# A change to a kernel

A Trainium2 kernel in raw Bass. Each change is traced through the code before it is run; then its result is given, and at the end why.

## The inputs

From the reference program:

~~~python
kernel_name = 'mk_prb_d1_jaxref_r2_944f6e'
~~~

The reference program's inputs, by name, type and shape:

~~~text
L0_attn_u: float32 [4, 4096, 512]
L0_attn_W_in: float32 [2288, 512]
L0_attn_dt_bias: float32 [32]
L0_attn_B_bias: float32 [32, 64]
L0_attn_C_bias: float32 [32, 64]
L0_attn_Bn_w: float32 [64]
L0_attn_Cn_w: float32 [64]
L0_attn_D: float32 [32]
L0_attn_W_out: float32 [512, 1024]
L0_ffn_Win: float32 [512, 64]
L0_ffn_bin_: float32 [64]
L0_ffn_W1: float32 [64, 16]
L0_ffn_b1: float32 [64, 16]
L0_ffn_W2: float32 [64, 16]
L0_ffn_b2: float32 [64]
L0_ffn_Wout: float32 [64, 512]
L0_ffn_bout: float32 [512]
~~~

## The kernel

This version passes the check below. Parts that the changes do not touch are left out, as marked.

~~~python
from contextlib import ExitStack
import numpy as np
import concourse.bass as bass
from concourse import mybir
F32, F32R, F16, I32 = mybir.dt.float32, mybir.dt.float32r, mybir.dt.float16, mybir.dt.int32
ALU = mybir.AluOpType
ACT = mybir.ActivationFunctionType
AX_X = mybir.AxisListType.X
RMAX = bass.bass_isa.ReduceOp.max
P = 128
NB, T = 4, 128
TOK = NB * T
DM, KD = 512, 4
NH, HD, DS = 32, 32, 64
DI = NH * HD
HG = 4
NG = NH // HG
NS = NG - 1
NS_DVE = 4
ROPE = 16
MID, INNER = 64, 16
HIDDEN_UPTO = (1, 3, 5, 7, 9, 11, 12, INNER)
NF = DS + 2 * ROPE + 1
WCOLS = 2 * DI + 3 * P
C_DTA, C_BC, C_FFN = 2 * DI, 2 * DI + P, 2 * DI + 2 * P
A_FLOOR, EPS = 1e-4, 1e-5
XN_SCALE, W_SCALE = 256.0, 4096.0
MAGIC = 1.5 * 2.0**23
TWO_PI_HI, TWO_PI_LO = 6.28125, 2 * np.pi - 6.28125
SIN_MAX = 3.1415925
A_LEAST = 1e-18
PC = {}
# ... lines 33 to 36 left out
N_PCOLS = sum(n for _, n in PC.values())
CC = {}
# ... lines 39 to 41 left out
N_CONST = sum(n for _, n in CC.values())
N_KEEP = CC["selcos"][0]
def hidden_units(g):
    return range(HIDDEN_UPTO[g - 1] if g else 0, HIDDEN_UPTO[g])
# ... lines 46 to 67 left out
    def __init__(self, sem, events, unit=1):
        self.sem, self.events, self.unit = sem, events, unit
    def at(self, it, k):
        return it * (self.events * self.unit) + k * self.unit
def mixer(nc, u, w_in, w_out, w_ffn, pcols, bout, mh_bias, consts, out, n_iter):
    with ExitStack() as ctx:
        def sb(name, shape, dt=F32):
            return ctx.enter_context(nc.sbuf_tensor(name, shape, dt))
        def sb_both(name, shape):
            with nc.sbuf_tensor(name + "_r", shape, F32R) as rounded:
                pass
            return sb(name, shape), rounded
        def sem(name):
            return ctx.enter_context(nc.semaphore(name))
        counts = []
        def count(name, events, unit=1):
            c = Count(sem(name), events, unit)
            counts.append(c)
            return c
        w_hi = sb("w_hi", [P, KD, WCOLS], F16)
        w_lo = sb("w_lo", [P, KD, WCOLS], F16)
        wo, wo_r = sb_both("wo", [P, NG, DM])
        wo_hi = sb("wo_hi", [P, NS, DM], F32R)
        wf, wf_r = sb_both("wf", [P, DM])
        wf_hi = sb("wf_hi", [P, DM], F32R)
        cst = sb("cst", [P, N_KEEP])
        sel_r = sb("sel_r", [P, 2, P], F32R)
        pc = sb("pc", [P, N_PCOLS])
        bout_bc = sb("bout_bc", [P, DM])
# ... lines 97 to 116 left out
        feat = sb("feat", [P, TOK])
# ... lines 118 to 120 left out
        acc = sb("acc", [P, TOK // 2])
        arena, arena_r = sb_both("arena", [P, 24 * TOK])
        y_lo = arena_r[:, 0:8 * TOK].rearrange("p (g t) -> p g t", g=NG)
        y = arena[:, 0:8 * TOK].rearrange("p (g t) -> p g t", g=NG)
        bh = arena[:, 8 * TOK:12 * TOK].rearrange("p (s q t) -> p s q t", s=2, q=2)
        ch = arena[:, 12 * TOK:16 * TOK].rearrange("p (s q t) -> p s q t", s=2, q=2)
        y_hi = [arena_r[:, k * TOK:(k + 1) * TOK] for k in (20, 21, 10, 11, 14, 15, 22)]
        lt = arena[:, 16 * TOK:20 * TOK]
        decay = lt.rearrange("p (u j b q t) -> p u j b q t", u=2, j=2, b=2, q=2)
        xs = arena[:, 20 * TOK:24 * TOK].rearrange("p (s i b c) -> p s i b c", s=2, i=2, b=NB)
        x_t = sb("x_t", [P, 2, TOK])
        sig = sb("sig", [P, TOK])
        gate, gate_r = sb_both("gate", [P, 2, TOK])
        ecum = sb("ecum", [P, 2, TOK])
        yc = sb("yc", [P, TOK])
        dx = sb("dx", [P, TOK])
        fs = sb("fs", [NF, NB, P])
        state = sb("state", [P, NH // 2, NB, HD])
        res = sb("res", [P, 2, DM])
        rms_a, rms_b = yc, sig
        xb, lg = xn[0:64, 0, :], xn[0:64, 1, :]
        th, kr, kk = xn[64:96, 0, :], xn[64:96, 1, :], xn[64:96, 2, :]
        tr2, gg = xn[0:NH, 2, :], xn[0:NH, 3, :]
        dt_, av, cum, wd = (lt[0:NH, i * TOK:(i + 1) * TOK] for i in range(4))
        banks = [ctx.enter_context(nc.psum_tensor(f"bank{i}", [P, TOK], F32)) for i in range(8)]
# ... lines 146 to 148 left out
        def col(name, i=0, rows=slice(0, P)):
            a, _ = PC[name]
            return pc[rows, a + i:a + i + 1]
        def const(name, rows=slice(0, P)):
            a, n = CC[name]
            return cst[rows, a:a + n] if a < N_KEEP else bshare[rows, a - N_KEEP:a - N_KEEP + n]
        ds_col = scales[:, 0:1]
        w_scale = scales[:, 12:13]
        nds_col = scales[:, 1:2]
        wds_col = scales[:, 2:3]
        trig_r = arena_r[:, 23 * TOK:24 * TOK]
        acc_r = gate_r[:, 1, :].rearrange("p (s c) -> p s c", s=2)
        loaded, ind_ready, st_zero = sem("loaded"), sem("ind_ready"), sem("st_zero")
        stage_in = [sem(f"stage_in{k}") for k in range(KD)]
        absmax_done, allmax_done, scale_done = sem("absmax_done"), sem("allmax_done"), sem("scale_done")
        hi_done, lo_done, mh_done = sem("hi_done"), sem("lo_done"), sem("mh_done")
        wo_hi_done, wo_lo_done = sem("wo_hi_done"), sem("wo_lo_done")
# ... lines 166 to 172 left out
        dt_ok, decay_rate, ea_ok, a_ok, lna_ok = count("dt_ok", 2), count("decay_rate", 1), count("ea_ok", 1), count("a_ok", 2), count("lna_ok", 1)
        cum_ok, cum_hi, cum_lo = count("cum_ok", NB), count("cum_hi", 2), count("cum_lo", 1)
        wd_ok, we_ok, gdt_ok, hm_ok, hm_mm, gw_ok = count("wd_ok", 1), count("we_ok", 1), count("gdt_ok", 1), count("hm_ok", 1), count("hm_mm", 1), count("gw_ok", 1)
        dend_ok, dend_mm, dec_ok = count("dend_ok", NB), count("dend_mm", 1), count("dec_ok", 2)
        sq_ok, ms_mm, ms_ln, rms_ok, bcn_ok = count("sq_ok", 1), count("ms_mm", 1), count("ms_ln", 1), count("rms_ok", 1), count("bcn_ok", 1)
        cos_mm, sin_mm, cos_ok, sinx_ok = count("cos_mm", 1), count("sin_mm", 1), count("cos_ok", 1), count("sinx_ok", 1)
        base_ok, share, top_ok, ft_mm, ft_ok = count("base_ok", 2), count("share", 7), count("top_ok", 1), count("ft_mm", 1), count("ft_ok", 1)
        s_ok, relu_ok, acc_ok = count("s_ok", 2), count("relu_ok", INNER), count("acc_ok", INNER)
        x_mm, z_mm, xt_ok, tr_mm, xs_ok = count("x_mm", NG), count("z_mm", NG), count("xt_ok", NG), count("tr_mm", NG), count("xs_ok", 2 * NG)
        sig_ok, gate_ok = count("sig_ok", 3 * NG), count("gate_ok", NG)
        h1_ok, h2_ok = count("h1_ok", 4 * NG), count("h2_ok", 4 * NG)
        diff_mm, cb_mm, exp_ok, mask_ok, s_mul = count("diff_mm", 2 * NG), count("cb_mm", 2 * NG), count("exp_ok", 2 * NG), count("mask_ok", 2 * NG), count("s_mul", 2 * NG)
        pool_step, dve_step, sp_step = sem("pool_step"), sem("dve_step"), sem("sp_step")
        y_mm, t1_ok, yc_ok = count("y_mm", 2 * NG), count("t1_ok", 2 * NG), count("yc_ok", 2 * NG)
        e_mm, e_ok = count("e_mm", NG), count("e_ok", NG)
        dx_ok, ysum_ok, y_ok = count("dx_ok", NG), count("ysum_ok", NG), count("y_ok", NG)
        f_mm, fs_ok, h_mm, faded, state_ok = count("f_mm", NG), count("fs_ok", NG), count("h_mm", NG), count("faded", NG), count("state_ok", NG)
        acc_hi, acc_lo = count("acc_hi", 2), count("acc_lo", 2)
        y_hi_ok, y_lo_dve, y_lo_pool = count("y_hi_ok", NS), count("y_lo_dve", NS_DVE), count("y_lo_pool", NS - NS_DVE)
        out_mm, res_ok, out_ok = count("out_mm", NB), count("res_ok", NB), count("out_ok", NB)
        res_in = [count(f"res_in{i}", 2, 16) for i in range(2)]
        stored = [count(f"stored{i}", 2, 16) for i in range(2)]
        def loop(eng, main, tail):
            tail(0, False, True)
            if n_iter > 1:
                with eng.Fori(1, n_iter) as it:
                    main(it, True)
                    tail(it, True, True)
            main(n_iter, False)
            tail(n_iter, True, False)
# ... lines 203 to 209 left out
        def _(sp):
# ... lines 211 to 216 left out
            sp.dma_start(pc[:, :], pcols).then_inc(loaded, 16)
            sp.dma_start(bout_bc[:, :], bout.broadcast_to([P, DM])).then_inc(loaded, 16)
            sp.dma_start(mh[DS:DS + ROPE, :, :], mh_bias[0:1].broadcast_to([ROPE, NH, DS])).then_inc(loaded, 16)
            sp.dma_start(mh[DS + ROPE:NF, :, :], mh_bias[1:2].broadcast_to([ROPE + 1, NH, DS])).then_inc(loaded, 16)
            sp.dma_start(mh[0:DS, :, :], mh_bias[1:2].broadcast_to([DS, NH, DS])).then_inc(loaded, 16)
            sp.dma_start(wo[:, :, :], w_out.rearrange("(k p) n -> p k n", p=P)).then_inc(loaded, 16)
            sp.dma_start(wf[:, :], w_ffn).then_inc(loaded, 16)
            def load_u(n):
# ... lines 225 to 234 left out
                sp.dma_start(xn[:, :, :], u_chunk[n - 1]).then_inc(u_in.sem, 16)
            def main(it, pre):
                if pre:
                    load_u(it + 1)
                for b in range(2):
                    sp.wait_ge(stored[b].sem, stored[b].at(it, 0))
                    sp.sem_inc(sp_step, 1)
                    sp.dma_start(res[:, b, :], u_chunk[it - 1, :, b, :]).then_inc(res_in[b].sem, 16)
            def tail(it, outs, pre):
                if not outs:
                    load_u(1)
                    return
                for b in range(NB):
                    sp.wait_ge(out_ok.sem, out_ok.at(it, b + 1))
                    sp.sem_inc(sp_step, 1)
                    sp.dma_start(out_chunk[it - 1, :, b, :], res[:, b % 2, :]).then_inc(stored[b % 2].sem, 16)
                    if b < 2:
                        sp.wait_ge(stored[b].sem, stored[b].at(it, 1))
                        sp.sem_inc(sp_step, 1)
                        sp.dma_start(res[:, b, :], u_chunk[it - 1, :, b + 2, :]).then_inc(res_in[b].sem, 16)
# ... lines 255 to 259 left out
        def _(pool):
            pool.wait_ge(absmax_done, KD)
            pool.wait_ge(scale_done, 1)
            nc.gpsimd.partition_all_reduce(scales[:, 9:10], scales[:, 8:9], P, RMAX).then_inc(allmax_done, 1)
            nc.gpsimd.memset(state[:, :, :, :], 0.0).then_inc(st_zero, 1)
            pool.wait_ge(loaded, 16 * n_loads)
            nc.gpsimd.tensor_tensor(mh[:, :, :], mh[:, :, :], const("mmask", slice(0, NF)).unsqueeze(1).broadcast_to([NF, NH, DS]),
                                    ALU.mult).then_inc(mh_done, 1)
            pool.wait_ge(mh_done, 1)
            nc.gpsimd.tensor_tensor(mh[:, :, :], mh[:, :, :], const("mone", slice(0, NF)).unsqueeze(1).broadcast_to([NF, NH, DS]),
                                    ALU.add).then_inc(mh_done, 1)
            pool.wait_ge(wo_hi_done, 2)
            nc.gpsimd.tensor_tensor(wo_r[:, 0:NS, :], wo[:, 0:NS, :], wo_hi[:, :, :].bitcast(F32),
                                    ALU.subtract).then_inc(wo_lo_done, 1)
            nc.gpsimd.tensor_tensor(wf_r[:, :], wf[:, :], wf_hi[:, :].bitcast(F32), ALU.subtract).then_inc(wo_lo_done, 1)
            def mask(it, n):
                pool.wait_ge(exp_ok.sem, exp_ok.at(it, n))
                pool.sem_inc(pool_step, 1)
                v = decay[:, (n - 1) % 2].rearrange("p j b q t -> p (j b q) t")
                nc.gpsimd.affine_select(out=v, in_=v, compare_op=ALU.is_ge, fill=0.0, base=0,
                                        pattern=[[0, 8], [1, T]], channel_multiplier=-1).then_inc(mask_ok.sem, 1)
            def finish(it, g):
                pool.wait_ge(xt_ok.sem, xt_ok.at(it, g + 1))
                pool.wait_ge(y_ok.sem, y_ok.at(it, g))
                pool.sem_inc(pool_step, 1)
                nc.gpsimd.tensor_scalar(dx[:, :], x_t[:, g % 2, :], col("D", g), None, ALU.mult).then_inc(dx_ok.sem, 1)
                pool.wait_ge(dx_ok.sem, dx_ok.at(it, g + 1))
                pool.wait_ge(yc_ok.sem, yc_ok.at(it, 2 * g + 2))
                nc.gpsimd.tensor_tensor(dx[:, :], dx[:, :], yc[:, :], ALU.add).then_inc(ysum_ok.sem, 1)
                pool.wait_ge(ysum_ok.sem, ysum_ok.at(it, g + 1))
                pool.wait_ge(gate_ok.sem, gate_ok.at(it, g + 1))
                pool.wait_ge(out_mm.sem, out_mm.at(it, 0))
                nc.gpsimd.tensor_tensor(y[:, g, :], dx[:, :], gate[:, g % 2, :], ALU.mult).then_inc(y_ok.sem, 1)
            def main(it, pre):
                for g in range(NG):
                    if g:
                        finish(it, g - 1)
                    mask(it, 2 * g + 2)
                    if g + 1 < NG:
                        mask(it, 2 * g + 3)
                    pool.wait_ge(y_mm.sem, y_mm.at(it, 2 * g + 2))
                    pool.wait_ge(dec_ok.sem, dec_ok.at(it, 2))
                    pool.wait_ge(state_ok.sem, state_ok.at(it, g + 1 - NG))
                    s = state[:, 2 * g:2 * g + 2]
                    d = dec[:, :, 2 * g:2 * g + 2].rearrange("p b q -> p q b").unsqueeze(3).broadcast_to([P, 2, NB, HD])
                    nc.gpsimd.tensor_tensor(s, s, d, ALU.mult).then_inc(faded.sem, 1)
                finish(it, NG - 1)
            def tail(it, outs, pre):
                if not outs:
                    pool.wait_ge(st_zero, 1)
                else:
                    for k in range(NS_DVE, NS):
                        pool.wait_ge(y_hi_ok.sem, y_hi_ok.at(it, k + 1))
                        nc.gpsimd.tensor_tensor(y_lo[:, k, :], y[:, k, :], y_hi[k].bitcast(F32),
                                                ALU.subtract).then_inc(y_lo_pool.sem, 1)
                    for b in range(NB):
                        pool.wait_ge(res_in[b % 2].sem, res_in[b % 2].at(it, b // 2 + 1))
                        nc.gpsimd.tensor_tensor(res[:, b % 2, :], res[:, b % 2, :], bout_bc[:, :], ALU.add).then_inc(res_ok.sem, 1)
                if pre:
                    mask(it + 1, 1)
            pool.wait_ge(loaded, 16 * n_loads)
            loop(pool, main, tail)
        @block.scalar
        def _(act):
            nc.scalar.preload_act_table_set("natural_log_exp_and_others")
            act.wait_ge(scale_done, 4)
            for k in range(KD):
                act.wait_ge(stage_in[k], 16)
                nc.scalar.activation(w_hi[:, k, :], stage[k], ACT.Copy, scale=w_scale).then_inc(hi_done, 1)
            act.wait_ge(loaded, 16 * n_loads)
            nc.scalar.activation(wo_hi[:, :, :], wo[:, 0:NS, :], ACT.Copy).then_inc(wo_hi_done, 1)
            nc.scalar.activation(wf_hi[:, :], wf[:, :], ACT.Copy).then_inc(wo_hi_done, 1)
            def norm(n):
                act.wait_ge(bn2.sem, bn2.at(n, NB))
                nc.scalar.activation(nt[:, 0, :], mv[:, :, 1], ACT.Ln, bias=col("eps")).then_inc(var_ln.sem, 1)
                act.wait_ge(var_ln.sem, var_ln.at(n, 1))
                act.wait_ge(normed.sem, normed.at(n - 1, NB))
                nc.scalar.activation(nt[:, 1, :], nt[:, 0, :], ACT.Exp, scale=-0.5).then_inc(rstd0.sem, 1)
# ... lines 338 to 347 left out
                                                     ACT.Exp, bias=gw[:, 2 * i + b, h:h + 1])
                e.then_inc(exp_ok.sem, 1)
            def x_out(it, g):
                act.wait_ge(x_mm.sem, x_mm.at(it, g + 1))
                act.wait_ge(dx_ok.sem, dx_ok.at(it, g - 1))
                act.wait_ge(tr_mm.sem, tr_mm.at(it, g - 1))
                nc.scalar.activation(x_t[:, g % 2, :], gp0[:, :], ACT.Copy, scale=ds_col).then_inc(xt_ok.sem, 1)
            def sigmoid(it, g):
                act.wait_ge(z_mm.sem, z_mm.at(it, g + 1))
                act.wait_ge(gate_ok.sem, gate_ok.at(it, g))
                nc.scalar.activation(sig[:, :], gp1[:, :], ACT.Exp, scale=nds_col).then_inc(sig_ok.sem, 1)
                act.wait_ge(sig_ok.sem, sig_ok.at(it, 3 * g + 1))
                nc.scalar.activation(sig[:, :], sig[:, :], ACT.Ln, bias=1.0).then_inc(sig_ok.sem, 1)
                act.wait_ge(sig_ok.sem, sig_ok.at(it, 3 * g + 2))
                nc.scalar.activation(sig[:, :], sig[:, :], ACT.Exp, scale=-1.0).then_inc(sig_ok.sem, 1)
            def e_out(it, g):
                act.wait_ge(e_mm.sem, e_mm.at(it, g + 1))
                act.wait_ge(yc_ok.sem, yc_ok.at(it, 2 * g - 2))
                nc.scalar.activation(ecum[:, g % 2, :], cA[:, :], ACT.Exp).then_inc(e_ok.sem, 1)
            def hidden(it, j):
                act.wait_ge(s_ok.sem, s_ok.at(it, 2))
                act.wait_ge(acc_ok.sem, acc_ok.at(it, j - 1))
                nc.scalar.activation(relu[:, j % 2, :], s_mid[:, :], ACT.Relu, bias=col("b1", j),
                                     scale=col("W1", j)).then_inc(relu_ok.sem, 1)
            def high_y(it, blocks):
                for k in blocks:
                    act.wait_ge(y_ok.sem, y_ok.at(it, k + 1))
                    nc.scalar.activation(y_hi[k], y[:, k, :], ACT.Copy).then_inc(y_hi_ok.sem, 1)
            def high_acc(it):
                act.wait_ge(acc_ok.sem, acc_ok.at(it, INNER))
                act.wait_ge(y_ok.sem, y_ok.at(it, NG))
                for h in range(2):
                    r = slice(MID * h, MID * h + MID)
                    nc.scalar.activation(acc_r[r, h, :], acc[r, :], ACT.Copy).then_inc(acc_hi.sem, 1)
            def high_half(n, k):
                act.wait_ge(z_mm.sem, z_mm.at(n, 0))
                act.wait_ge(xt_mm.sem, xt_mm.at(n, k + 1))
                nc.scalar.activation(x_hi[:, k, :], xt_bank[k][:, :], ACT.Copy).then_inc(hi_ok.sem, 1)
            def main(it, pre):
                for g in range(NG):
                    exp_diff(it, 2 * g + 2)
# ... lines 389 to 401 left out
                    act.wait_ge(f_mm.sem, f_mm.at(it, g + 1))
                    act.wait_ge(h_mm.sem, h_mm.at(it, g))
                    nc.scalar.activation(fs[:, :, :], gp0[0:NF, :].rearrange("p (b c) -> p b c", b=NB),
                                         ACT.Copy).then_inc(fs_ok.sem, 1)
            def tail(it, outs, pre):
                n = it + 1
                if outs:
                    act.wait_ge(f_mm.sem, f_mm.at(it, NG))
                    high_y(it, range(NS_DVE))
                    if not pre:
                        high_y(it, range(NS_DVE, NS))
                        high_acc(it)
                if not pre:
                    return
                if not outs:
                    norm(n)
                    for k in range(KD):
# ... lines 419 to 428 left out
                nc.scalar.activation(lg, lg, ACT.Ln, bias=1.0).then_inc(soft.sem, 1)
                act.wait_ge(bc_mm.sem, bc_mm.at(n, 1))
                act.wait_ge(ysum_ok.sem, ysum_ok.at(it, NG))
                act.wait_ge(share.sem, share.at(n - 1, 5))
                nc.scalar.activation(rms_a[:, :], gp0[:, :], ACT.Square, scale=ds_col).then_inc(sq_ok.sem, 1)
                if outs:
                    high_y(it, range(NS_DVE, NS))
                    high_acc(it)
                nc.scalar.activation(tr2, cA[64:96, :], ACT.Exp, scale=scales[64:96, 1:2]).then_inc(trap_e.sem, 1)
                act.wait_ge(trap_e.sem, trap_e.at(n, 1))
                nc.scalar.activation(tr2, tr2, ACT.Ln, bias=1.0).then_inc(trap_e.sem, 1)
                act.wait_ge(trap_e.sem, trap_e.at(n, 2))
                nc.scalar.activation(tr2, tr2, ACT.Exp, scale=-1.0).then_inc(trap_e.sem, 1)
                act.wait_ge(angle.sem, angle.at(n, 7))
                act.wait_ge(ft_mm.sem, ft_mm.at(n - 1, 1))
                act.wait_ge(sin_mm.sem, sin_mm.at(n - 1, 1))
                nc.scalar.activation(feat[DS:DS + 2 * ROPE, :], th, ACT.Sin).then_inc(sin_ok.sem, 1)
                nc.scalar.preload_act_table_set("natural_log_exp_and_others")
                act.wait_ge(sin_ok.sem, sin_ok.at(n, 1))
                nc.scalar.activation(trig_r[DS:DS + 2 * ROPE, :], feat[DS:DS + 2 * ROPE, :], ACT.Copy).then_inc(trig_hi.sem, 1)
                act.wait_ge(ffn_mm.sem, ffn_mm.at(n, 1))
                act.wait_ge(relu_ok.sem, relu_ok.at(it, INNER))
# ... lines 451 to 465 left out
                nc.scalar.activation(cosx[:, :], cA[:, :], ACT.Identity, bias=col("onerow")).then_inc(cos_ok.sem, 1)
                act.wait_ge(sin_mm.sem, sin_mm.at(n, 1))
                nc.scalar.activation(sinx[:, :], gp1[:, :], ACT.Copy).then_inc(sinx_ok.sem, 1)
                act.wait_ge(cum_ok.sem, cum_ok.at(n, NB))
                act.wait_ge(diff_mm.sem, diff_mm.at(it, 2 * NG))
                act.wait_ge(e_mm.sem, e_mm.at(it, NG))
                act.wait_ge(dend_ok.sem, dend_ok.at(it, NB))
                nc.scalar.activation(cum_r[0:NH, :], cum, ACT.Copy).then_inc(cum_hi.sem, 1)
                act.wait_ge(hm_mm.sem, hm_mm.at(it, 1))
                nc.scalar.activation(hm[2 * NH:, :], cum, ACT.Copy, scale=-1.0).then_inc(cum_hi.sem, 1)
                act.wait_ge(wd_ok.sem, wd_ok.at(n, 1))
                nc.scalar.activation(wd, wd, ACT.Exp).then_inc(we_ok.sem, 1)
# ... lines 478 to 480 left out
                nc.scalar.activation(gw[:, :, :], gp0[:, 0:NB * 3 * NH].rearrange("p (b h) -> p b h", b=NB),
                                     ACT.Copy).then_inc(gw_ok.sem, 1)
                act.wait_ge(dend_mm.sem, dend_mm.at(n, 1))
                act.wait_ge(faded.sem, faded.at(it, NG))
                for j in range(2):
                    r = slice(DS * j, DS * j + DS)
                    nc.scalar.activation(dec[r, :, :], gp1[r, 0:NB * NH].rearrange("p (b q j) -> p b q j", b=NB, j=2)[:, :, :, j],
                                         ACT.Exp).then_inc(dec_ok.sem, 1)
                act.wait_ge(share.sem, share.at(n, 7))
                nc.scalar.activation(feat[0:DS, :], bshare[0:DS, :], ACT.Copy).then_inc(top_ok.sem, 1)
                nc.scalar.activation(bshare[DS:, :], bshare[0:DS, :], ACT.Copy).then_inc(base_ok.sem, 1)
                nc.scalar.activation(cshare[0:DS, :], cshare[DS:, :], ACT.Copy).then_inc(base_ok.sem, 1)
                act.wait_ge(ft_mm.sem, ft_mm.at(n, 1))
                act.wait_ge(f_mm.sem, f_mm.at(it, NG))
                nc.scalar.activation(feat_t[:, :, :], cB[:, 0:NB * NF].rearrange("p (b f) -> p b f", b=NB),
                                     ACT.Copy).then_inc(ft_ok.sem, 1)
                x_out(n, 0)
                exp_diff(n, 1)
                e_out(n, 0)
                act.wait_ge(share.sem, share.at(n, 7))
                sigmoid(n, 0)
            loop(act, main, tail)
        @block.vector
        def _(dve):
# ... lines 505 to 521 left out
            def split_weights(blocks):
                for k in blocks:
                    dve.wait_ge(hi_done, k + 1)
                    nc.vector.scalar_tensor_tensor(out=w_lo[:, k, :], in0=stage[k], scalar=w_scale, in1=w_hi[:, k, :],
                                                   op0=ALU.mult, op1=ALU.subtract).then_inc(lo_done, 1)
            split_weights((0, 1))
            dve.wait_ge(loaded, 16 * n_loads)
            nc.vector.tensor_copy(ind_r[:, :], const("ind", slice(0, 64))).then_inc(ind_ready, 1)
            nc.vector.tensor_copy(ind_ch[:, :, :], const("ind", slice(0, 64)).unsqueeze(2).broadcast_to([64, NH, HD])).then_inc(ind_ready, 1)
            nc.vector.tensor_scalar(ones_r[:, :], const("ident", slice(0, 64)), 0.0, 1.0, ALU.mult, ALU.add).then_inc(ind_ready, 1)
            nc.vector.memset(feat[96:128, :], 1.0).then_inc(ind_ready, 1)
            half = slice(DS, P)
            nc.vector.tensor_copy(sel_r[half, 0, :], const("selcos", half)).then_inc(ind_ready, 1)
            nc.vector.tensor_copy(sel_r[half, 1, :], const("selsin", half)).then_inc(ind_ready, 1)
            dve.wait_ge(ind_ready, 6)
            nc.vector.tensor_scalar(wds_col, scales[:, 10:11], undo, col("normw"), ALU.mult, ALU.mult).then_inc(scale_done, 1)
            dve.wait_ge(scale_done, 7)
            def statistics(n, entries):
                dve.wait_ge(u_in.sem, u_in.at(n, 1))
                for b in entries:
                    nc.vector.bn_stats(stats[:, b, :], xn[:, b, :]).then_inc(bn1.sem, 1)
                for b in entries:
                    dve.wait_ge(bn1.sem, bn1.at(n, b + 1))
                    dve.sem_inc(dve_step, 1)
                    nc.vector.bn_aggr(mv[:, b, :], stats[:, b, :]).then_inc(bn2.sem, 1)
            def refine(n):
                dve.wait_ge(rstd0.sem, rstd0.at(n, 1))
                nc.vector.tensor_tensor(nt[:, 2, :], nt[:, 1, :], nt[:, 1, :], ALU.mult).then_inc(newton.sem, 1)
                dve.wait_ge(newton.sem, newton.at(n, 1))
                nc.vector.scalar_tensor_tensor(out=nt[:, 3, :], in0=mv[:, :, 1], scalar=col("eps"), in1=nt[:, 2, :],
                                               op0=ALU.add, op1=ALU.mult).then_inc(newton.sem, 1)
                dve.wait_ge(newton.sem, newton.at(n, 2))
                nc.vector.tensor_scalar(nt[:, 4, :], nt[:, 3, :], -0.5 * XN_SCALE, 1.5 * XN_SCALE, ALU.mult, ALU.add).then_inc(newton.sem, 1)
                dve.wait_ge(newton.sem, newton.at(n, 3))
                nc.vector.tensor_tensor(nt[:, 0, :], nt[:, 4, :], nt[:, 1, :], ALU.mult).then_inc(newton.sem, 1)
            def norm(n, entries):
                dve.wait_ge(newton.sem, newton.at(n, 4))
                for b in entries:
                    nc.vector.tensor_scalar(xn[:, b, :], xn[:, b, :], mv[:, b, 0:1], nt[:, 0, b:b + 1],
                                            ALU.subtract, ALU.mult).then_inc(normed.sem, 1)
            def low_half(n, k):
                dve.wait_ge(hi_ok.sem, hi_ok.at(n, k + 1))
                nc.vector.tensor_tensor(x_lo[:, k, :], xt_bank[k][:, :], x_hi[:, k, :], ALU.subtract).then_inc(lo_ok.sem, 1)
# ... lines 565 to 575 left out
            def scale_x(it, g):
                dve.wait_ge(tr_mm.sem, tr_mm.at(it, g + 1))
                dve.wait_ge(f_mm.sem, f_mm.at(it, g - 1))
                dve.wait_ge(gw_ok.sem, gw_ok.at(it, 1))
                src = gp0[:, :].rearrange("p (b h d) -> p b h d", b=NB, h=HG)
                for i in range(2):
                    w = gw[:, :, i * NH + g * HG:i * NH + (g + 1) * HG].unsqueeze(3).broadcast_to([P, NB, HG, HD])
                    nc.vector.tensor_tensor(xs[:, g % 2, i].rearrange("p b (h d) -> p b h d", h=HG), src, w,
                                            ALU.mult).then_inc(xs_ok.sem, 1)
            def silu(it, g):
                dve.wait_ge(sig_ok.sem, sig_ok.at(it, 3 * g + 3))
                dve.wait_ge(y_ok.sem, y_ok.at(it, g - 1))
                nc.vector.scalar_tensor_tensor(out=gate[:, g % 2, :], in0=gp1[:, :], scalar=ds_col, in1=sig[:, :],
                                               op0=ALU.mult, op1=ALU.mult).then_inc(gate_ok.sem, 1)
            def scores(it, n):
                dve.wait_ge(cb_mm.sem, cb_mm.at(it, n))
                dve.wait_ge(mask_ok.sem, mask_ok.at(it, n))
                for j in range(2):
                    v = decay[:, (n - 1) % 2, j].rearrange("p b q t -> p (b q t)")
                    m = nc.vector.tensor_tensor(v, cbank[j][:, :], v, ALU.mult)
                m.then_inc(s_mul.sem, 1)
            def combine(it, g, i):
                n = 2 * g + i + 1
                half = slice(i * 256, i * 256 + 256)
                dve.wait_ge(y_mm.sem, y_mm.at(it, n))
                dve.wait_ge(e_ok.sem, e_ok.at(it, g + 1))
                if i == 0:
                    dve.wait_ge(ysum_ok.sem, ysum_ok.at(it, g))
                nc.vector.tensor_tensor(yc[:, half], ybank[i][:, 256:512], ecum[:, g % 2, half], ALU.mult).then_inc(t1_ok.sem, 1)
                dve.wait_ge(t1_ok.sem, t1_ok.at(it, n))
                nc.vector.tensor_tensor(yc[:, half], ybank[i][:, 0:256], yc[:, half], ALU.add).then_inc(yc_ok.sem, 1)
            def update_state(it, g):
                dve.wait_ge(h_mm.sem, h_mm.at(it, g + 1))
                dve.wait_ge(faded.sem, faded.at(it, g + 1))
                s = state[:, 2 * g:2 * g + 2].rearrange("p q b d -> p (q b d)")
                nc.vector.tensor_tensor(s, gp1[:, 0:256], s, ALU.add).then_inc(state_ok.sem, 1)
            def hidden(it, j):
                dve.wait_ge(relu_ok.sem, relu_ok.at(it, j + 1))
                if j == 0:
                    dve.wait_ge(out_mm.sem, out_mm.at(it, 0))
                    nc.vector.tensor_scalar(acc[:, :], relu[:, 0, :], col("W2", 0), col("b2"), ALU.mult, ALU.add).then_inc(acc_ok.sem, 1)
                else:
                    dve.wait_ge(acc_ok.sem, acc_ok.at(it, j))
                    nc.vector.scalar_tensor_tensor(out=acc[:, :], in0=relu[:, j % 2, :], scalar=col("W2", j), in1=acc[:, :],
                                                   op0=ALU.mult, op1=ALU.add).then_inc(acc_ok.sem, 1)
            def main(it, pre):
                for g in range(NG):
                    scores(it, 2 * g + 1)
# ... lines 624 to 658 left out
            def out_sum(it, b):
                dve.wait_ge(out_mm.sem, out_mm.at(it, b + 1))
                dve.wait_ge(res_ok.sem, res_ok.at(it, b + 1))
                nc.vector.tensor_tensor(res[:, b % 2, :], ybank[b % 2][:, :], res[:, b % 2, :], ALU.add).then_inc(out_ok.sem, 1)
            def low_acc(it):
                for h in range(2):
                    r, other = slice(MID * h, MID * h + MID), slice(MID * (1 - h), MID * (1 - h) + MID)
                    dve.wait_ge(acc_hi.sem, acc_hi.at(it, h + 1))
                    nc.vector.tensor_tensor(acc_r[other, h, :], acc[r, :], acc_r[r, h, :].bitcast(F32),
                                            ALU.subtract).then_inc(acc_lo.sem, 1)
            def low_y(it):
                for k in range(NS_DVE):
                    dve.wait_ge(y_hi_ok.sem, y_hi_ok.at(it, k + 1))
                    nc.vector.tensor_tensor(y_lo[:, k, :], y[:, k, :], y_hi[k].bitcast(F32),
                                            ALU.subtract).then_inc(y_lo_dve.sem, 1)
            def tail(it, outs, pre):
                n = it + 1
# ... lines 676 to 706 left out
                dve.wait_ge(angle.sem, angle.at(n, 6))
                nc.vector.tensor_scalar(th, th, SIN_MAX, -SIN_MAX, ALU.min, ALU.max).then_inc(angle.sem, 1)
                dve.wait_ge(soft.sem, soft.at(n, 3))
                dve.wait_ge(y_mm.sem, y_mm.at(it, 2 * NG))
                nc.vector.scalar_tensor_tensor(out=dt_, in0=xb[0:NH], scalar=0.0, in1=lg[0:NH], op0=ALU.max,
                                               op1=ALU.add).then_inc(dt_ok.sem, 1)
                nc.vector.scalar_tensor_tensor(out=av, in0=xb[NH:64], scalar=0.0, in1=lg[NH:64], op0=ALU.max,
                                               op1=ALU.add).then_inc(dt_ok.sem, 1)
                dve.wait_ge(dt_ok.sem, dt_ok.at(n, 2))
                nc.vector.scalar_tensor_tensor(out=av, in0=av, scalar=A_FLOOR, in1=dt_, op0=ALU.max,
                                               op1=ALU.mult).then_inc(decay_rate.sem, 1)
                if outs:
                    low_acc(it)
                dve.wait_ge(trap_e.sem, trap_e.at(n, 3))
                nc.vector.tensor_scalar(gg, tr2, -0.5, 1.0, ALU.mult, ALU.add).then_inc(trap.sem, 1)
                nc.vector.tensor_scalar(tr2, tr2, 0.5, A_LEAST, ALU.mult, ALU.max).then_inc(trap.sem, 1)
                dve.wait_ge(trap.sem, trap.at(n, 2))
                dve.wait_ge(hm_mm.sem, hm_mm.at(it, 1))
# ... lines 725 to 746 left out
                dve.wait_ge(cos_ok.sem, cos_ok.at(n, 1))
                nc.vector.tensor_tensor(rms_b[:, :], rms_a[:, :], cosx[:, :], ALU.mult).then_inc(share.sem, 1)
                dve.wait_ge(cum_hi.sem, cum_hi.at(n, 1))
                nc.vector.tensor_tensor(cum_r[NH:64, :], cum, cum_r[0:NH, :].bitcast(F32), ALU.subtract).then_inc(cum_lo.sem, 1)
# ... lines 751 to 759 left out
                for q in range(0, P, 32):
                    nc.vector.scalar_tensor_tensor(out=bshare[q ^ 32:(q ^ 32) + 32, :], in0=rms_a[q:q + 32, :], scalar=-1.0,
                                                   in1=sinx[q:q + 32, :], op0=ALU.mult, op1=ALU.mult).then_inc(share.sem, 1)
                dve.wait_ge(share.sem, share.at(n, 5))
                nc.vector.tensor_tensor(bshare[0:DS, :], bshare[0:DS, :], rms_b[0:DS, :], ALU.add).then_inc(share.sem, 1)
                nc.vector.tensor_tensor(cshare[DS:, :], bshare[DS:, :], rms_b[DS:, :], ALU.add).then_inc(share.sem, 1)
                if outs:
                    out_sum(it, 1)
                dve.wait_ge(base_ok.sem, base_ok.at(n, 2))
                heads(n, 0, 0)
                heads(n, 0, 1)
# ... lines 771 to 777 left out
        def _(pe):
            mm = nc.tensor.matmul
            def project(bank, c0):
                for k in range(KD):
                    for i, (w, x) in enumerate(((w_hi, x_hi), (w_hi, x_lo), (w_lo, x_hi))):
                        m = mm(bank[:, :], w[:, k, c0:c0 + P], x[:, k, :], start=(k == 0 and i == 0),
                               stop=(k == KD - 1 and i == 2))
                return m
            def project_mlp():
                for k in range(KD):
                    for i, (w, x) in enumerate(((w_hi, x_hi), (w_hi, x_lo), (w_lo, x_hi))):
                        for h in range(2):
                            m = mm(dA[MID * h:MID * h + MID, h * 256:h * 256 + 256], w[:, k, C_FFN + MID * h:C_FFN + MID * h + MID],
                                   x[:, k, h * 256:h * 256 + 256], start=(k == 0 and i == 0), stop=(k == KD - 1 and i == 2),
                                   skip_group_check=True)
                return m
# ... lines 794 to 842 left out
            def turn_x(it, g):
                pe.wait_ge(xt_ok.sem, xt_ok.at(it, g + 1))
                for b in range(NB):
                    m = nc.tensor.transpose(gp0[:, b * P:(b + 1) * P], x_t[:, g % 2, b * T:(b + 1) * T], const("ident"))
                m.then_inc(tr_mm.sem, 1)
            def spread_cum(it, g):
                if g == 0:
                    pe.wait_ge(cos_ok.sem, cos_ok.at(it, 1))
                pe.wait_ge(s_mul.sem, s_mul.at(it, 2 * g))
                mm(cA[:, :], ind_ch[:, g * HG:(g + 1) * HG, :].rearrange("p h d -> p (h d)"), cum_r[:, :],
                   start=True, stop=True).then_inc(e_mm.sem, 1)
            def to_heads(it, g):
                pe.wait_ge(fs_ok.sem, fs_ok.at(it, g + 1))
                for h in range(HG):
                    q, j = h // 2, h % 2
                    m = mm(gp1[DS * j:DS * j + DS, q * 128:q * 128 + 128].rearrange("p (b d) -> p b d", b=NB),
                           mh[:, g * HG + h, :], fs[:, :, HD * h:HD * h + HD], start=True, stop=True, skip_group_check=True)
                m.then_inc(h_mm.sem, 1)
            def turn_u(n, k):
                pe.wait_ge(normed.sem, normed.at(n, NB))
                for b in range(NB):
                    m = nc.tensor.transpose(xt_bank[k][:, b * T:(b + 1) * T], xn[:, b, k * P:(k + 1) * P], const("ident"))
                m.then_inc(xt_mm.sem, 1)
            def main(it, pre):
                n = it + 1
                for g in range(NG):
# ... lines 869 to 899 left out
                    elif pre:
                        pe.wait_ge(lo_ok.sem, lo_ok.at(n, 1))
                    pe.wait_ge(ft_ok.sem, ft_ok.at(it, 1))
                    for b in range(NB):
                        m = mm(gp0[0:NF, b * P:(b + 1) * P], feat_t[:, b, :], xs[:, g % 2, 1, b, :], start=True,
                               stop=True, skip_group_check=True)
                    m.then_inc(f_mm.sem, 1)
            def project_out(it, b, half):
                bank, tok = ybank[b % 2], b * T
                for k in range(4 * half, min(4 * half + 4, NS)):
                    if k == 0:
                        if b < 2:
                            pe.wait_ge(yc_ok.sem, yc_ok.at(it, 2 * NG - 1 + b))
                        else:
                            pe.wait_ge(out_ok.sem, out_ok.at(it, b - 1))
                    if k < NS_DVE:
                        pe.wait_ge(y_lo_dve.sem, y_lo_dve.at(it, k + 1))
                    else:
                        pe.wait_ge(y_lo_pool.sem, y_lo_pool.at(it, k - NS_DVE + 1))
                    hi, lo = y_hi[k][:, tok:tok + T], y_lo[:, k, tok:tok + T]
                    for i, (a, w) in enumerate(((hi, wo_hi[:, k, :]), (hi, wo_r[:, k, :]), (lo, wo_hi[:, k, :]))):
                        mm(bank[:, :], a, w, start=(k == 0 and i == 0), stop=False)
                if half == 1:
                    pe.wait_ge(y_ok.sem, y_ok.at(it, NG))
                    mm(bank[:, :], y[:, NG - 1, tok:tok + T], wo[:, NG - 1, :], start=False, stop=False)
                    h, cols = b // 2, slice((b % 2) * T, (b % 2 + 1) * T)
                    r = slice(MID * h, MID * h + MID)
                    pe.wait_ge(acc_lo.sem, acc_lo.at(it, h + 1))
                    mm(bank[:, :], acc_r[:, h, cols], wf_hi[:, :], start=False, stop=False)
                    mm(bank[:, :], acc_r[r, h, cols], wf_r[r, :], start=False, stop=True).then_inc(out_mm.sem, 1)
            def tail(it, outs, pre):
                n = it + 1
# ... lines 932 to 951 left out
                pe.wait_ge(sq_ok.sem, sq_ok.at(n, 1))
                mm(dB[:, :], const("mean"), rms_a[:, :], start=True, stop=True).then_inc(ms_mm.sem, 1)
                if outs:
                    project_out(it, 0, 0)
# ... lines 956 to 963 left out
                pe.wait_ge(state_ok.sem, state_ok.at(it, NG))
                mm(cA[:, :], sel_r[DS:, 0, :], trig_r[DS:, :], start=True, stop=True).then_inc(cos_mm.sem, 1)
                mm(gp1[:, :], sel_r[DS:, 1, :], trig_r[DS:, :], start=True, stop=True).then_inc(sin_mm.sem, 1)
                if outs:
                    project_out(it, 1, 1)
# ... lines 969 to 977 left out
                    m = nc.tensor.transpose(gp0[:, b * 96:(b + 1) * 96], hm[:, b * T:(b + 1) * T], const("ident", slice(0, 96))[:, 0:96])
                m.then_inc(hm_mm.sem, 1)
                diff(n, 1)
                spread_cum(n, 0)
                if outs:
                    project_out(it, 2, 1)
                pe.wait_ge(top_ok.sem, top_ok.at(n, 1))
                for b in range(NB):
                    m = nc.tensor.transpose(cB[:, b * NF:(b + 1) * NF], feat[0:NF, b * T:(b + 1) * T],
                                            const("ident", slice(0, NF))[:, 0:NF])
                m.then_inc(ft_mm.sem, 1)
                pe.wait_ge(gw_ok.sem, gw_ok.at(n, 1))
                project(gp0, 0).then_inc(x_mm.sem, 1)
                if outs:
                    project_out(it, 3, 0)
                turn_x(n, 0)
                if outs:
                    project_out(it, 3, 1)
                pe.wait_ge(dec_ok.sem, dec_ok.at(n, 2))
                project(gp1, DI).then_inc(z_mm.sem, 1)
            pe.wait_ge(loaded, 16 * n_loads)
            pe.wait_ge(ind_ready, 6)
            loop(pe, main, tail)
_OUTS = [((4, 4096, DM), 'float32')]
def layout(inp):
    i = {k: np.asarray(v) for k, v in inp.items()}
    w = i["L0_attn_W_in"]
    o = 2 * DI
    order = np.concatenate([np.arange(ROPE), np.arange(2 * ROPE, 3 * ROPE), np.arange(ROPE, 2 * ROPE), np.arange(3 * ROPE, DS)])
    swap = np.arange(DS) ^ 32
    z, x, bc, dta, ang = w[0:DI], w[DI:o], w[o:o + 2 * DS].reshape(2, DS, DM)[:, order].reshape(2 * DS, DM), w[o + 2 * DS:o + 2 * DS + 3 * NH], w[o + 2 * DS + 3 * NH:]
    ffn = i["L0_ffn_Win"].T
    w_in = np.concatenate([x, z, dta, ang, ang, bc, ffn, ffn]).T
    pcols = np.zeros((P, N_PCOLS), np.float32)
    part = {k: pcols[:, a:a + n] for k, (a, n) in PC.items()}
    part["normw"][:, 0] = np.concatenate([i["L0_attn_Bn_w"][order], i["L0_attn_Cn_w"][order]])
    part["dtbias"][0:NH, 0] = i["L0_attn_dt_bias"]
    part["phase"][96 + ROPE:, 0] = np.pi / 2
    part["onerow"][:, 0] = np.arange(P) % 32 >= ROPE
    part["eps"][:] = EPS
    twice = lambda a: np.concatenate([a, a])
    part["bin"][:, 0] = twice(i["L0_ffn_bin_"])
    part["b2"][:, 0] = twice(i["L0_ffn_b2"])
    part["W1"][:], part["b1"][:], part["W2"][:] = (twice(i["L0_ffn_" + k]) for k in ("W1", "b1", "W2"))
    part["D"][:] = np.repeat(i["L0_attn_D"], HD).reshape(NG, P).T
    for k, name in (("B", "L0_attn_B_bias"), ("C", "L0_attn_C_bias")):
        b = i[name][:, order].reshape(16, 2, DS)
        part["cA_" + k][:] = b.transpose(1, 2, 0).reshape(P, 16)
        part["cB_" + k][:] = b[:, :, swap].transpose(1, 2, 0).reshape(P, 16)
    b = i["L0_attn_B_bias"][:, order]
    mh_bias = np.stack([b[:, swap], b])
    return {"u": i["L0_attn_u"], "w_in": w_in, "w_out": i["L0_attn_W_out"].T, "w_ffn": twice(i["L0_ffn_Wout"]),
            "pcols": pcols, "bout": i["L0_ffn_bout"][None, :], "mh_bias": mh_bias, "consts": constants()}
def kernel(**inputs):
# ... lines 1032 to 1035 left out
    for name, a in layout(inputs).items():
        a = np.ascontiguousarray(a)
        arrays[f"in_{name}_dram"] = a
        args.append(nc.dram_tensor(f"in_{name}_dram", a.shape, mybir.dt.from_np(a.dtype), kind="ExternalInput").ap())
    for i, (shape, dtype) in enumerate(_OUTS):
        args.append(nc.dram_tensor(f"out_{i}_dram", shape, mybir.dt.from_np(np.dtype(dtype)), kind="ExternalOutput").ap())
# ... lines 1042 to 1045 left out
~~~

## The check

Each version is built for the chip and then run in the instruction-level simulator with its race detector on. The run must end, and the outputs must be finite and agree with the reference within bounds. A version can fail by a data race, a semaphore race, a deadlock, NaN or inf, wrong values, a read of memory that it has not written, or a refusal by the build. The simulator fills memory that was never written with NaN and refuses most reads of bytes that still belong to an earlier tile. The race detector takes semaphore waits and drains, with what follows from them, as order. Queue order serves between TensorE's matmuls and transposes, except in the row-tile case below; on another engine it does not order a compute instruction's write after an earlier compute instruction's read, whatever the distance. It also counts as data races, when nothing orders them, two engines on one PSUM bank and 32-partition quadrant, reads included; two matmuls from different row tiles of one tiling mode into one bank and quadrant; and two Pool instructions in which different Q7 cores both read or both write the same 16 partitions, the cores being counted from each operand's start partition. A wait on an engine's compute instruction covers its earlier compute instructions. Most reads of SBUF or PSUM bytes last written under another tensor's name are refused, padding included.

## Change 1, to the kernel above

~~~diff
--- before.py
+++ after.py
@@ -15,8 +15,7 @@
 DI = NH * HD
 HG = 4
 NG = NH // HG
-NS = NG - 1
-NS_DVE = 4
+NS_DVE = 5
 ROPE = 16
 MID, INNER = 64, 16
 HIDDEN_UPTO = (1, 3, 5, 7, 9, 11, 12, INNER)
@@ -87,7 +86,7 @@
         w_hi = sb("w_hi", [P, KD, WCOLS], F16)
         w_lo = sb("w_lo", [P, KD, WCOLS], F16)
         wo, wo_r = sb_both("wo", [P, NG, DM])
-        wo_hi = sb("wo_hi", [P, NS, DM], F32R)
+        wo_hi = sb("wo_hi", [P, NG, DM], F32R)
         wf, wf_r = sb_both("wf", [P, DM])
         wf_hi = sb("wf_hi", [P, DM], F32R)
         cst = sb("cst", [P, N_KEEP])
@@ -124,17 +123,17 @@
         y = arena[:, 0:8 * TOK].rearrange("p (g t) -> p g t", g=NG)
         bh = arena[:, 8 * TOK:12 * TOK].rearrange("p (s q t) -> p s q t", s=2, q=2)
         ch = arena[:, 12 * TOK:16 * TOK].rearrange("p (s q t) -> p s q t", s=2, q=2)
-        y_hi = [arena_r[:, k * TOK:(k + 1) * TOK] for k in (20, 21, 10, 11, 14, 15, 22)]
+        y_hi = [arena_r[:, k * TOK:(k + 1) * TOK] for k in (20, 21, 10, 11, 14, 15, 22, 23)]
         lt = arena[:, 16 * TOK:20 * TOK]
         decay = lt.rearrange("p (u j b q t) -> p u j b q t", u=2, j=2, b=2, q=2)
         xs = arena[:, 20 * TOK:24 * TOK].rearrange("p (s i b c) -> p s i b c", s=2, i=2, b=NB)
-        x_t = sb("x_t", [P, 2, TOK])
+        x_t, x_r = sb_both("x_t", [P, 2, TOK])
         sig = sb("sig", [P, TOK])
         gate, gate_r = sb_both("gate", [P, 2, TOK])
         ecum = sb("ecum", [P, 2, TOK])
         yc = sb("yc", [P, TOK])
         dx = sb("dx", [P, TOK])
-        fs = sb("fs", [NF, NB, P])
+        fs = feat[0:NF, :].rearrange("p (b c) -> p b c", b=NB)
         state = sb("state", [P, NH // 2, NB, HD])
         res = sb("res", [P, 2, DM])
         rms_a, rms_b = yc, sig
@@ -156,7 +155,7 @@
         w_scale = scales[:, 12:13]
         nds_col = scales[:, 1:2]
         wds_col = scales[:, 2:3]
-        trig_r = arena_r[:, 23 * TOK:24 * TOK]
+        trig_r = x_r[:, 0, :]
         acc_r = gate_r[:, 1, :].rearrange("p (s c) -> p s c", s=2)
         loaded, ind_ready, st_zero = sem("loaded"), sem("ind_ready"), sem("st_zero")
         stage_in = [sem(f"stage_in{k}") for k in range(KD)]
@@ -176,7 +175,7 @@
         dend_ok, dend_mm, dec_ok = count("dend_ok", NB), count("dend_mm", 1), count("dec_ok", 2)
         sq_ok, ms_mm, ms_ln, rms_ok, bcn_ok = count("sq_ok", 1), count("ms_mm", 1), count("ms_ln", 1), count("rms_ok", 1), count("bcn_ok", 1)
         cos_mm, sin_mm, cos_ok, sinx_ok = count("cos_mm", 1), count("sin_mm", 1), count("cos_ok", 1), count("sinx_ok", 1)
-        base_ok, share, top_ok, ft_mm, ft_ok = count("base_ok", 2), count("share", 7), count("top_ok", 1), count("ft_mm", 1), count("ft_ok", 1)
+        base_ok, share, one_ok, top_ok, ft_mm, ft_ok = count("base_ok", 2), count("share", 7), count("one_ok", 1), count("top_ok", 1), count("ft_mm", 1), count("ft_ok", 1)
         s_ok, relu_ok, acc_ok = count("s_ok", 2), count("relu_ok", INNER), count("acc_ok", INNER)
         x_mm, z_mm, xt_ok, tr_mm, xs_ok = count("x_mm", NG), count("z_mm", NG), count("xt_ok", NG), count("tr_mm", NG), count("xs_ok", 2 * NG)
         sig_ok, gate_ok = count("sig_ok", 3 * NG), count("gate_ok", NG)
@@ -188,7 +187,7 @@
         dx_ok, ysum_ok, y_ok = count("dx_ok", NG), count("ysum_ok", NG), count("y_ok", NG)
         f_mm, fs_ok, h_mm, faded, state_ok = count("f_mm", NG), count("fs_ok", NG), count("h_mm", NG), count("faded", NG), count("state_ok", NG)
         acc_hi, acc_lo = count("acc_hi", 2), count("acc_lo", 2)
-        y_hi_ok, y_lo_dve, y_lo_pool = count("y_hi_ok", NS), count("y_lo_dve", NS_DVE), count("y_lo_pool", NS - NS_DVE)
+        y_hi_ok, y_lo_dve, y_lo_pool = count("y_hi_ok", NG), count("y_lo_dve", NS_DVE), count("y_lo_pool", NG - NS_DVE)
         out_mm, res_ok, out_ok = count("out_mm", NB), count("res_ok", NB), count("out_ok", NB)
         res_in = [count(f"res_in{i}", 2, 16) for i in range(2)]
         stored = [count(f"stored{i}", 2, 16) for i in range(2)]
@@ -269,7 +268,7 @@
             nc.gpsimd.tensor_tensor(mh[:, :, :], mh[:, :, :], const("mone", slice(0, NF)).unsqueeze(1).broadcast_to([NF, NH, DS]),
                                     ALU.add).then_inc(mh_done, 1)
             pool.wait_ge(wo_hi_done, 2)
-            nc.gpsimd.tensor_tensor(wo_r[:, 0:NS, :], wo[:, 0:NS, :], wo_hi[:, :, :].bitcast(F32),
+            nc.gpsimd.tensor_tensor(wo_r[:, :, :], wo[:, :, :], wo_hi[:, :, :].bitcast(F32),
                                     ALU.subtract).then_inc(wo_lo_done, 1)
             nc.gpsimd.tensor_tensor(wf_r[:, :], wf[:, :], wf_hi[:, :].bitcast(F32), ALU.subtract).then_inc(wo_lo_done, 1)
             def mask(it, n):
@@ -308,7 +307,7 @@
                 if not outs:
                     pool.wait_ge(st_zero, 1)
                 else:
-                    for k in range(NS_DVE, NS):
+                    for k in range(NS_DVE, NG):
                         pool.wait_ge(y_hi_ok.sem, y_hi_ok.at(it, k + 1))
                         nc.gpsimd.tensor_tensor(y_lo[:, k, :], y[:, k, :], y_hi[k].bitcast(F32),
                                                 ALU.subtract).then_inc(y_lo_pool.sem, 1)
@@ -327,7 +326,7 @@
                 act.wait_ge(stage_in[k], 16)
                 nc.scalar.activation(w_hi[:, k, :], stage[k], ACT.Copy, scale=w_scale).then_inc(hi_done, 1)
             act.wait_ge(loaded, 16 * n_loads)
-            nc.scalar.activation(wo_hi[:, :, :], wo[:, 0:NS, :], ACT.Copy).then_inc(wo_hi_done, 1)
+            nc.scalar.activation(wo_hi[:, :, :], wo[:, :, :], ACT.Copy).then_inc(wo_hi_done, 1)
             nc.scalar.activation(wf_hi[:, :], wf[:, :], ACT.Copy).then_inc(wo_hi_done, 1)
             def norm(n):
                 act.wait_ge(bn2.sem, bn2.at(n, NB))
@@ -351,6 +350,8 @@
                 act.wait_ge(x_mm.sem, x_mm.at(it, g + 1))
                 act.wait_ge(dx_ok.sem, dx_ok.at(it, g - 1))
                 act.wait_ge(tr_mm.sem, tr_mm.at(it, g - 1))
+                if g == 0:
+                    act.wait_ge(sin_mm.sem, sin_mm.at(it, 1))
                 nc.scalar.activation(x_t[:, g % 2, :], gp0[:, :], ACT.Copy, scale=ds_col).then_inc(xt_ok.sem, 1)
             def sigmoid(it, g):
                 act.wait_ge(z_mm.sem, z_mm.at(it, g + 1))
@@ -409,7 +410,7 @@
                     act.wait_ge(f_mm.sem, f_mm.at(it, NG))
                     high_y(it, range(NS_DVE))
                     if not pre:
-                        high_y(it, range(NS_DVE, NS))
+                        high_y(it, range(NS_DVE, NG))
                         high_acc(it)
                 if not pre:
                     return
@@ -432,7 +433,7 @@
                 act.wait_ge(share.sem, share.at(n - 1, 5))
                 nc.scalar.activation(rms_a[:, :], gp0[:, :], ACT.Square, scale=ds_col).then_inc(sq_ok.sem, 1)
                 if outs:
-                    high_y(it, range(NS_DVE, NS))
+                    high_y(it, range(NS_DVE, NG))
                     high_acc(it)
                 nc.scalar.activation(tr2, cA[64:96, :], ACT.Exp, scale=scales[64:96, 1:2]).then_inc(trap_e.sem, 1)
                 act.wait_ge(trap_e.sem, trap_e.at(n, 1))
@@ -441,6 +442,9 @@
                 nc.scalar.activation(tr2, tr2, ACT.Exp, scale=-1.0).then_inc(trap_e.sem, 1)
                 act.wait_ge(angle.sem, angle.at(n, 7))
                 act.wait_ge(ft_mm.sem, ft_mm.at(n - 1, 1))
+                act.wait_ge(h_mm.sem, h_mm.at(it, NG))
+                act.wait_ge(xt_ok.sem, xt_ok.at(it, NG - 1))
+                act.wait_ge(dx_ok.sem, dx_ok.at(it, NG - 1))
                 act.wait_ge(sin_mm.sem, sin_mm.at(n - 1, 1))
                 nc.scalar.activation(feat[DS:DS + 2 * ROPE, :], th, ACT.Sin).then_inc(sin_ok.sem, 1)
                 nc.scalar.preload_act_table_set("natural_log_exp_and_others")
@@ -529,11 +533,10 @@
             nc.vector.tensor_copy(ind_r[:, :], const("ind", slice(0, 64))).then_inc(ind_ready, 1)
             nc.vector.tensor_copy(ind_ch[:, :, :], const("ind", slice(0, 64)).unsqueeze(2).broadcast_to([64, NH, HD])).then_inc(ind_ready, 1)
             nc.vector.tensor_scalar(ones_r[:, :], const("ident", slice(0, 64)), 0.0, 1.0, ALU.mult, ALU.add).then_inc(ind_ready, 1)
-            nc.vector.memset(feat[96:128, :], 1.0).then_inc(ind_ready, 1)
             half = slice(DS, P)
             nc.vector.tensor_copy(sel_r[half, 0, :], const("selcos", half)).then_inc(ind_ready, 1)
             nc.vector.tensor_copy(sel_r[half, 1, :], const("selsin", half)).then_inc(ind_ready, 1)
-            dve.wait_ge(ind_ready, 6)
+            dve.wait_ge(ind_ready, 5)
             nc.vector.tensor_scalar(wds_col, scales[:, 10:11], undo, col("normw"), ALU.mult, ALU.mult).then_inc(scale_done, 1)
             dve.wait_ge(scale_done, 7)
             def statistics(n, entries):
@@ -715,6 +718,10 @@
                 dve.wait_ge(dt_ok.sem, dt_ok.at(n, 2))
                 nc.vector.scalar_tensor_tensor(out=av, in0=av, scalar=A_FLOOR, in1=dt_, op0=ALU.max,
                                                op1=ALU.mult).then_inc(decay_rate.sem, 1)
+                dve.wait_ge(ft_mm.sem, ft_mm.at(n - 1, 1))
+                dve.wait_ge(h_mm.sem, h_mm.at(it, NG))
+                dve.sem_inc(dve_step, 1)
+                nc.vector.memset(feat[96:128, :], 1.0).then_inc(one_ok.sem, 1)
                 if outs:
                     low_acc(it)
                 dve.wait_ge(trap_e.sem, trap_e.at(n, 3))
@@ -906,7 +913,7 @@
                     m.then_inc(f_mm.sem, 1)
             def project_out(it, b, half):
                 bank, tok = ybank[b % 2], b * T
-                for k in range(4 * half, min(4 * half + 4, NS)):
+                for k in range(4 * half, 4 * half + 4):
                     if k == 0:
                         if b < 2:
                             pe.wait_ge(yc_ok.sem, yc_ok.at(it, 2 * NG - 1 + b))
@@ -920,8 +927,6 @@
                     for i, (a, w) in enumerate(((hi, wo_hi[:, k, :]), (hi, wo_r[:, k, :]), (lo, wo_hi[:, k, :]))):
                         mm(bank[:, :], a, w, start=(k == 0 and i == 0), stop=False)
                 if half == 1:
-                    pe.wait_ge(y_ok.sem, y_ok.at(it, NG))
-                    mm(bank[:, :], y[:, NG - 1, tok:tok + T], wo[:, NG - 1, :], start=False, stop=False)
                     h, cols = b // 2, slice((b % 2) * T, (b % 2 + 1) * T)
                     r = slice(MID * h, MID * h + MID)
                     pe.wait_ge(acc_lo.sem, acc_lo.at(it, h + 1))
@@ -981,6 +986,7 @@
                 spread_cum(n, 0)
                 if outs:
                     project_out(it, 2, 1)
+                pe.wait_ge(one_ok.sem, one_ok.at(n, 1))
                 pe.wait_ge(top_ok.sem, top_ok.at(n, 1))
                 for b in range(NB):
                     m = nc.tensor.transpose(cB[:, b * NF:(b + 1) * NF], feat[0:NF, b * T:(b + 1) * T],
@@ -996,7 +1002,7 @@
                 pe.wait_ge(dec_ok.sem, dec_ok.at(n, 2))
                 project(gp1, DI).then_inc(z_mm.sem, 1)
             pe.wait_ge(loaded, 16 * n_loads)
-            pe.wait_ge(ind_ready, 6)
+            pe.wait_ge(ind_ready, 5)
             loop(pe, main, tail)
 _OUTS = [((4, 4096, DM), 'float32')]
 def layout(inp):
~~~

### Trace

1. Hunks in order.
- `NS` goes; `NS_DVE` becomes 5.
- `wo_hi` grows to NG=8 blocks.
- `y_hi` gains arena slot 23.
- `x_t` gets an F32R twin `x_r`.
- `fs` becomes a view of `feat`.
- `trig_r` moves from arena slot 23 to `x_r[:, 0, :]`.
- `one_ok` is added.
- `y_hi_ok` counts 8, `y_lo_dve` 5, `y_lo_pool` 3.
- The `wo_r` and `wo_hi` setup covers 8 blocks; the Pool and ACT loops end at NG.
- `x_out` at g=0 waits for `sin_mm`.
- ACT waits for `h_mm`, `xt_ok` and `dx_ok` before the Sin.
- The one-row memset moves from setup to the DVE tail, and `ind_ready` falls to 5.
- `project_out` runs 8 split blocks and drops the plain fp32 block.
- PE waits for `one_ok` before transposing `feat`.

2. Space and views. `wo_hi` adds 512 x 4 = 2048 bytes per partition. The old `fs` took 4 x 128 x 4 = 2048 bytes, now released. `x_r` comes from `sb_both`, which takes, frees and retakes the same range. The net is zero. `feat[0:NF, :]` has 512 columns and splits into 4 x 128; NF = 64+32+1 = 97, as before. One semaphore is added; the full total cannot be formed, but the printed ones stand below the 256 on the core, of which some are reserved.

3. Counts. The remaining `ind_ready` increments are `ind_r`, `ind_ch`, `ones_r` and two `sel_r` copies: 5, matching both waits. In `project_out`, half 0 takes k=0..3 with `y_lo_dve` 1..4. Half 1 takes k=4 with `y_lo_dve` 5, and k=5,6,7 with `y_lo_pool` 1,2,3. DVE `low_y` makes 5 and Pool `range(5, 8)` makes 3. ACT makes 5+3 = 8 `y_hi_ok`, in either tail branch. A base such as `at(1, 1)` = 2 for `one_ok` presumes a first-round credit. All new names go through `count`, which appends to `counts`; the code that uses that list is left out.

4. Does `y_hi[7]` in slot 23 strike `xs`? `xs` slots are 20,21 for g even and 22,23 for g odd. The last reader of slot 23 is `f_mm` at g=7, reading `xs[:, 1, 1]`. ACT waits `f_mm.at(it, NG)` at the tail's start, so the write follows. The next `xs` write there is `scale_x(n, 1)`, behind `tr_mm.at(n, 2)`. PE issues that transpose after `project_out(it, 3, 1)`, and matmuls complete in program order by the Trainium skill's TensorE page. Pool's read of `y_hi[7]` precedes its `y_lo_pool` increment, which PE awaited. The old occupant, `trig_r`, has left the slot.

5. Is k=4, now in the early `high_y`, safe in slot 14? That is `ch` with s=1. Its PE reads for the last group belong to main; some lines there are left out, but `f_mm` of g=7 is the last instruction printed in main, and its completion covers earlier PE reads. Slots 10 and 11 of `bh` are already written at this same place. Later `ch` writers sit in `heads`, which is left out; the slot and its last reader (`project_out`, half 1) are the same as before.

6. Is `y_lo[7]` in place safe? ACT waits `y_ok` 8 before writing `y_hi[7]`; Pool waits `y_hi_ok` 8 before subtracting. So Pool's earlier write of `y[7]` has finished. PE reads `y_lo` under `arena_r`, the name that wrote it. The dropped `y_ok` wait is covered by `y_lo_pool` 3. Next trip's `y` write waits `out_mm.at(it, 0)`, all earlier outputs. Operands `y_lo`, `y_hi`, `wo_hi` and `wo_r` are F32R for block 7 too, and start stays on k=0 while stop is on the last `wf_r` matmul.

7. `wo_r` in place: ACT reads all 8 blocks of `wo`, Pool waits `wo_hi_done` 2, then writes `wo_r[7]` under its own name. No later read of plain `wo` remains in the printed lines.

8. `trig_r` over `x_t[0]`. The last users of `x_t[0]` in a trip are g=6: the ACT write (`xt_ok` 7), Pool's D product (`dx_ok` 7) and PE's `turn_x` (`tr_mm` 7). The new ACT waits name the first two. `h_mm` at NG covers the third, since `to_heads` of g=7 waits `fs_ok` 8, which follows `f_mm` 8, which needs `xs` and so the transposes. Rows 64:96 are written by the ACT copy. Rows 96:128, read through `trig_r[DS:, :]`, have a writer among left-out lines; it uses the same variable, so it moves with the view. Subtracting the rounded half would require `trig_hi`, but that wait is not printed.

9. Overwriting `trig_r` again: `x_out(n, 0)` waits `sin_mm.at(n, 1)`. PE issues `cos_mm` before it, so both reads are complete. Then `x_t[0]` is written whole under `x_t` before `turn_x` or Pool reads it.

10. `feat` as `fs`. In main at g=0 the ACT copy writes rows 0:97 after `f_mm.at(it, 1)`. PE reached that after the `ft_mm` transposes and after `cos_mm`, so PE's readers of `feat` are done. Could a DVE trig reader of rows 64:96 still run? Its output rows feed `cos_mm`, which must follow it. Row 96's memset by DVE is ordered by PE's `one_ok` wait ahead of `ft_mm`, then `f_mm`, so the copy comes later.

11. Rebuilding `feat`. Rows 64:96 by Sin follow `h_mm` 8, hence all `fs` reads. Rows 0:64 by `top_ok` come later on the same ACT queue, behind that passed wait. Row 96 by the memset waits both `ft_mm.at(n - 1, 1)` and `h_mm` 8. The memset starts at partition 96 over 32 rows, as it did in setup. On the first trip all rows 0:97 are written before the transpose, with PE waiting `one_ok` and `top_ok`; `top_ok` on ACT covers the earlier Sin. No unwritten row is read.

12. Can the new waits deadlock? DVE now waits `h_mm` 8 before `low_acc`, and PE's half 1 needs `acc_lo`. If `to_heads(it, 7)` came after a half-1 `project_out` on PE, they would wait on each other. The call lies in left-out tail lines. The printed tail waits `state_ok` at NG before `cos_mm`; that needs `h_mm` 8, so the call is before `cos_mm`. Its only input is `fs_ok` 8, produced at ACT's main end. Printed half-1 calls for b=1,2,3 come after `cos_mm`; only b=0's could precede, and its place is left out. On ACT, `h_mm` before the Sin is needed anyway by `cos_mm`; `dx_ok` 7 and `xt_ok` 7 are from main. The `one_ok` wait is after the DVE memset with no cycle visible.

13. Weighing. Names, counts, space and lifetimes close. The riskiest new access is `fs` sharing `feat`, closed by `act.wait_ge(h_mm.sem, h_mm.at(it, NG))`, the DVE twin of it, and `pe.wait_ge(one_ok.sem, one_ok.at(n, 1))`. The remaining doubt is the position of the last `to_heads`, a possible deadlock without printed support. The forecast is a pass.

Verdict before the run: it passes the check (chance of passing: 83 in 100).

### Result

The version passed the check.

## Why change 1 passed

A near version failed with a data race:

~~~text
RaceCondition: Serialization hazard (Pool instruction with Q7 core 6 writing SBUF partitions 96-111 then Pool instruction with Q7 core 0 writing SBUF partitions 96-111): the earlier instruction is Pool instruction #12 and engine Pool is only synchronized with Pool instructions through #9 when the current instruction issues; two Q7 cores both reading, or both writing, the same 16 SBUF partitions at the same time can corrupt data and hang the Pool engine (seen on trn2 hardware). Make the Pool engine wait for the earlier instruction's completion before it issues the current one.
Earlier instruction:
[cut]
~~~

From that version to this one:

~~~diff
--- before.py
+++ after.py
@@ -305,8 +305,4 @@
                 finish(it, NG - 1)
             def tail(it, outs, pre):
-                if pre:
-                    pool.wait_ge(h_mm.sem, h_mm.at(it, NG))
-                    pool.sem_inc(pool_step, 1)
-                    nc.gpsimd.memset(feat[96:128, :], 1.0).then_inc(one_ok.sem, 1)
                 if not outs:
                     pool.wait_ge(st_zero, 1)
@@ -723,4 +719,8 @@
                 nc.vector.scalar_tensor_tensor(out=av, in0=av, scalar=A_FLOOR, in1=dt_, op0=ALU.max,
                                                op1=ALU.mult).then_inc(decay_rate.sem, 1)
+                dve.wait_ge(ft_mm.sem, ft_mm.at(n - 1, 1))
+                dve.wait_ge(h_mm.sem, h_mm.at(it, NG))
+                dve.sem_inc(dve_step, 1)
+                nc.vector.memset(feat[96:128, :], 1.0).then_inc(one_ok.sem, 1)
                 if outs:
                     low_acc(it)
~~~

The easiest place to break was the refill of row 96. `fs` is now a view of `feat[0:NF, :]`, so the ACT copy overwrites the ones in every group and they must be rewritten each trip. This version does it on DVE: `nc.vector.memset(feat[96:128, :], 1.0)`, after `ft_mm.at(n - 1, 1)` and `h_mm.at(it, NG)`, with `one_ok` holding PE's transpose.

The near version put that memset on Pool. By the check's counting, which the message bears out, cores count from the operand's start partition. A memset starting at 96 therefore has core 0 writing partitions 96-111, while in a 128-partition Pool write core 6 owns them. The message reports exactly core 6 then core 0, Pool synchronized only through #9 when #12 was the earlier writer. The rule comes from the message and the check. The later instruction is the memset at the tail's start, the only printed Pool write that starts at partition 96; #12 is likely a setup write, such as `wf_r`, since the first tail runs right after setup and the `h_mm` wait asks nothing new of Pool's own writes. The cut text does not name either.

On DVE no Q7 core takes part, so that pair cannot arise. The message and skill agree that Pool order is no barrier between cores.

On a chip. No chip run of this version is shown, and a pass in the simulator leaves that open.

The trace in hindsight. The forecast was right. Steps 10 and 11 decided it: they order the `fs` copy, the Sin and the DVE memset around `ft_mm`, `f_mm` and `h_mm`. They did not ask why the memset is on DVE, so the Pool core hazard went unseen.

Step 8 states nothing false, but rests in part on left-out lines: "Subtracting the rounded half would require `trig_hi`, but that wait is not printed" supposes a wait whose writer is left out; what is printed is `act.wait_ge(sin_ok.sem, sin_ok.at(n, 1))` and the increment of `trig_hi`, so the writer of rows 96:128 stayed unchecked.

Step 5 (last `bh` and `ch` readers, `heads`) and step 12 (place of `to_heads`) rested on left-out lines. The pass settles the deadlock doubt of step 12 for the check. Recounted: `ind_ready` 5, `y_lo_dve` 5, `y_lo_pool` 3, `y_hi_ok` 8.

To carry over. When a constant row must be rewritten inside a loop because its buffer became shared, check which engine writes it: a Pool write starting at partition 96 uses other Q7 cores than a 128-partition Pool write, and needs a wait or an explicit drain that covers that earlier Pool instruction.
